# A change to a kernel

A Trainium2 kernel in raw Bass. Each change is traced through the code before it is run; then its result is given, and at the end why.

## The inputs

From the reference program:

~~~python
kernel_name = 'mk_conv_seq_d1_conv_nhwc512_08b3f2'
_drawn_inputs = setup_inputs
def setup_inputs(seed: int = 0):
    np.random.seed(seed)
    _w = jnp.asarray
    def _rec_inputs():
        import jax
        import jax.numpy as jnp
        _gk = jax.random.key(seed)
        x = 7.22e-05 + 1 * jax.random.normal(jax.random.fold_in(_gk, 1), (16, 32, 32, 512), jnp.float32)
        return x
    x = _rec_inputs()
    def _L0_conv_setup():
        import jax, jax.numpy as jnp
        import numpy as np
        CH = 512
        HEADS = 8
        HEAD_CH = 64
        HIDDEN = HEADS * HEAD_CH
        GROUPS = 32
        EPS = 1e-05
        def group_norm(x, scale, offset):
            b, h, w, c = x.shape
            xg = x.reshape(b, h, w, GROUPS, c // GROUPS)
            mean = jnp.mean(xg, axis=(1, 2, 4), keepdims=True)
            var = jnp.var(xg, axis=(1, 2, 4), keepdims=True)
            xg = (xg - mean) * jax.lax.rsqrt(var + EPS)
            return xg.reshape(b, h, w, c) * scale + offset
        key = jax.random.key(seed)
        ks = jax.random.split(key, 6)
        x = jax.random.normal(ks[0], (16, 32, 32, CH), dtype=jnp.float32)
        gn_scale = jnp.ones((CH,), dtype=jnp.float32)
        gn_offset = jnp.zeros((CH,), dtype=jnp.float32)
        w_qkv = jax.random.normal(ks[1], (CH, 3 * HIDDEN), dtype=jnp.float32) * 0.02
        w_out = jax.random.normal(ks[2], (HIDDEN, CH), dtype=jnp.float32) * 0.02
        b_out = jax.random.normal(ks[3], (CH,), dtype=jnp.float32) * 0.02
        return {'x': x, 'gn_scale': gn_scale, 'gn_offset': gn_offset, 'w_qkv': w_qkv, 'w_out': w_out, 'b_out': b_out}
    _L0_conv_all = _L0_conv_setup()
    _L0_conv_in = {k: v for k, v in _L0_conv_all.items() if k in ('gn_scale', 'gn_offset', 'w_qkv', 'w_out', 'b_out', )}
    del _L0_conv_all
    return {
        "x": x,
        "L0_conv_gn_scale": _L0_conv_in["gn_scale"],
        "L0_conv_gn_offset": _L0_conv_in["gn_offset"],
        "L0_conv_w_qkv": _L0_conv_in["w_qkv"],
        "L0_conv_w_out": _L0_conv_in["w_out"],
        "L0_conv_b_out": _L0_conv_in["b_out"],
    }
def setup_inputs(seed=0):
    import zlib
    import numpy as np
    out = dict(_drawn_inputs(seed))
    spreads = {'L0_conv_gn_scale': (1.0, 0.6), 'L0_conv_gn_offset': (0.0, 0.742)}
    factors = {'L0_conv_b_out': 3.014}
    for name, (base, spread) in spreads.items():
        noise = np.random.default_rng([zlib.crc32(name.encode()), seed]).standard_normal(out[name].shape)
        drawn = base * np.exp(spread * noise) if base else spread * noise
        out[name] = jnp.asarray(drawn.astype(out[name].dtype))
    for name, factor in factors.items():
        out[name] = (out[name] * factor).astype(out[name].dtype)
    return out
~~~

## The kernel

This version passes the check below. Parts that the changes do not touch are left out, as marked.

~~~python
import numpy as np
import concourse.bass as bass
from concourse import mybir
from contextlib import ExitStack
F32, F16, I32 = mybir.dt.float32, mybir.dt.float16, mybir.dt.int32
ACT = mybir.ActivationFunctionType
ALU = mybir.AluOpType
AX = mybir.AxisListType
P = 128
B, TOK, CH = 16, 1024, 512
HEADS, HD = 8, 64
GROUP = 16
EPS = 1e-5
CC = CH // P
TB = TOK // P
HALF = 512
VW = 130
LO = HD + 1
PV_COLS = 3 * (LO + HD) + LO
UNITS = 64
TOP = 2.0 ** 14
ROWC = 2.0 ** 15
PLACED, PLACED_LOW = 2 * 16, 16
SHIFT_UP = 8 * float(np.log(2.0))
EXPONENT = 0x7F800000
RSQRT_GUESS = float(0x5F3759DF)
NEWTON = 3
PIECES = 2 * CC
NORMED_MAX = float(GROUP * TOK) ** 0.5
Q_SCALE, K_SCALE, V_SCALE = 3, 4, 5
Q_HI, Q_LO, K_HI, K_LO = range(4)
DVE_STEPS = 3
COEF_STEPS = 5
TOP_LEAD = 8
def head_slot(pair, hh):
    return (pair % 2) * 2 + hh
def rows_of(hh):
    return slice(hh * HD, hh * HD + HD)
def v_slot(head):
    return head + 4 if head < 4 else head - 4
def unit_max(step, u, last=False):
    head, qb = divmod(16 * step + u + TOP_LEAD, TB)
    return [] if last and head == HEADS else [("max", head // 2 % 4, head % 2, qb)]
def unit_shift(step, u, last=False):
    return [2 * head_of(step, u) + qb // 4 for _, pair, hh, qb in unit_max(step, u, last) if qb % 4 == 3]
def head_of(step, u):
    return (16 * step + u + TOP_LEAD) // TB
def unit_stats(step, u, last=False):
    kind = {(0, 15): "mean", (1, 3): "var"}.get((step, u))
    return [(kind,)] if kind and not last else []
def stats_before(step, u, last=False):
    return unit_stats(step, u - 1, last) if u > 0 else unit_stats(step - 1, 15, last) if step > 0 else []
JOBS = [["qk"] * 3 + ["out"] * 4 + ["qk"], ["qk"] * 3 + ["out"] * 4 + ["qk"],
        ["qk"] * 3 + ["v"] * 4 + ["qk"], ["qk"] * 3 + ["v"] * 4 + ["qk"]]
def unit_job(step, u, first=False, last=False):
    j = u // 2
    kind = JOBS[step][j]
    if kind == "qk":
        ahead, n = divmod(j + 1, 8)
        use = ("qk", (step + 1 + ahead) % 4, "qk"[n % 2], n // 2)
        return [] if last and next_image(use, step) else [use]
    if kind == "out":
        return [] if first else [("out", j - 3 + 4 * step)]
    return [] if last else [("v", j - 3 + 4 * (step - 2))]
def next_image(use, step):
    return use[0] == "v" or (use[0] == "qk" and step >= 2 and use[1] < 2)
def job_before(step, u, first=False, last=False):
    return unit_job(step, u - 1, first, last) if u % 2 == 0 and u > 0 else []
def unit_part(step, u, last=False):
    return [("part", u % TB, u // TB)] if last and step == 3 else []
TURNS = {(0, 1): ("xt", 0), (0, 3): ("xt", 1), (0, 4): ("ot", 3), (0, 5): ("xt", 2), (0, 8): ("xt", 3),
         (2, 0): ("ot", 0), (2, 8): ("ot", 1), (3, 4): ("ot", 2)}
def unit_turn(step, u, first=False, last=False):
    use = TURNS.get((step, u))
    if use is None or (last and use[0] == "xt") or (first and step == 0 and use[0] == "ot"):
        return []
    return [use]
def turn_late(step, u):
    return (step, u) == (0, 5)
def maxima_first(u):
    return u % 4 == 2
def ring_of(first=False, last=False):
    ring = []
    for v in range(UNITS):
        ring += [("score", v)] + unit_turn(v // 16, v % 16, first, last)
    return ring
BN_AT = {(0, 5): (0, 2), (0, 7): (4, 6), (0, 11): (1, 3), (0, 13): (5, 7)}
AGGREGATE_AT, NEWTON_AT = (0, 14), (1, 5)
Z_AT = [(1, 8), (1, 10), (1, 13), (1, 15), (2, 2), (2, 5), (2, 7), (2, 10)]
TANH_AT = [(1, 9), (1, 11), (1, 14), (2, 0), (2, 3), (2, 6), (2, 8), (2, 11)]
SILU_FROM = (1, 10)
BIAS_AT = {(3, 0): 0, (3, 2): 1, (3, 5): 2, (3, 6): 3}
LATE_BIAS_AT = {(1, 0): 4, (1, 2): 5, (1, 6): 6, (1, 8): 7}
def silu_ops(step, u):
    n = 16 * step + u - 16 * SILU_FROM[0] - SILU_FROM[1]
    first = 3 * (n // 2) + 2 * (n % 2)
    return [divmod(k, 4) for k in range(first, first + 2 - n % 2) if 0 <= k < 4 * PIECES]
def image_of_tops(b, step, u):
    return b + (16 * step + u + TOP_LEAD) // (8 * HEADS)
def image_of(use, b, step):
    if use[0] == "xt" or next_image(use, step):
        return b + 1
    if use[0] == "out" or (use[0] == "ot" and step == 0):
        return b - 1
    return b
JOBS_PROLOGUE = [("qk", 0, "qk"[i % 2], i // 2) for i in range(4)] + [("v", t) for t in range(TB)] + [("qk", 1, "q", 0)]
PROLOGUE = ([("mean",), ("var",)] + JOBS_PROLOGUE[:4]
            + [use for t in range(TB) for use in [("v", t)] + ([("max", 0, 0, t - 2)] if t >= 2 else [])]
            + [JOBS_PROLOGUE[-1], ("max", 0, 0, 6), ("max", 0, 0, 7)])
TOPS = ("max", "mean", "var")
IMAGE_JOBS = [x for s in range(4) for u in range(0, 16, 2) for x in unit_job(s, u)]
HI_PARTS = ("qk", "v")
class Count:
    PER_IMAGE = {"side": len(IMAGE_JOBS), "hi": sum(x[0] in HI_PARTS for x in IMAGE_JOBS),
                 "top": HEADS * TB + 2}
    def __init__(self, side=0, hi=0, top=0, ring=0, mark=None):
        self.side, self.hi, self.top, self.ring = side, hi, top, ring
        self.mark = dict(mark or {"qk": 0, "v": 0})
    def passed(self, use):
        if use[0] in TOPS:
            self.top = self.top + 1
            return
        self.side = self.side + 1
        self.hi = self.hi + (use[0] in HI_PARTS)
        if use[0] in self.mark:
            self.mark[use[0]] = self.side
    def next_slot(self):
        slot = self.ring % 2
        self.ring = self.ring + 1
        return slot
    def later(self, images):
        n = {name: images * per for name, per in self.PER_IMAGE.items()}
        return Count(self.side + n["side"], self.hi + n["hi"], self.top + n["top"], self.ring,
                     {kind: at + n["side"] for kind, at in self.mark.items()})
assert len(ring_of()) % 2 == 0 and B % 2 == 0
def wait(eng, sem, count):
    if not isinstance(count, int) or count > 0:
        eng.wait_ge(sem, count)
def conv_attention(nc, x, gamma, beta, w_qkv, w_out, b_out, out):
    x_blocks = x.rearrange("b h w c -> (b h w) c").rearrange("(n p) c -> n p c", p=P)
    out_blocks = out.rearrange("b h w c -> (b h w) c").rearrange("(n p) c -> n p c", p=P)
    ctx = ExitStack()
    with ctx:
        def sb(name, shape, dt):
            return ctx.enter_context(nc.sbuf_tensor(name, shape, dt))
        def ps(name, shape, dt):
            return ctx.enter_context(nc.psum_tensor(name, shape, dt))
        def sem(name):
            return ctx.enter_context(nc.semaphore(name))
        ident32 = sb("ident32", [P, P], F32)
        group_mean = sb("group_mean", [P, P], F32)
        gam = sb("gam", [P, CC], F32)
        bet = sb("bet", [P, CC], F32)
        bias = sb("bias", [P, CH], F32)
        wq = sb("wq", [P, 2, CC, 3 * CH], F16)
        wo = sb("wo", [P, 2, CC, CH], F16)
        red = sb("red", [P, 8], F32)
        red_w = sb("red_w", [P, CC], F32)
        top = sb("top", [P, 8], F32)
        pw = sb("pw", [P, 8], F32)
        sc = sb("sc", [P, 8], F32)
        inv = sb("inv", [P, 8], F32)
        tot = sb("tot", [P, 8], F32)
        cns = sb("cns", [P, 4], F32)
        absg = sb("absg", [P, CC], F32)
        absb = sb("absb", [P, CC], F32)
        bound = sb("bound", [P, CC], F32)
        bound16 = sb("bound16", [P, CC], F16)
        X = sb("X", [P, 2, CC, TOK], F32)
        xn = X[:, :, :, :].rearrange("p a c n -> p (a c n)").bitcast(F16).rearrange(
            "p (a c h j n) -> p a c h j n", a=2, c=CC, h=2, j=2)
        x_in = sb("x_in", [P, 2, CH], F32)
        z = sb("z", [P, 2, HALF], F32)
        th = sb("th", [P, 2, HALF], F32)
        st = sb("st", [P, CC, 12], F32)
        mv = sb("mv", [P, CC, 2], F32)
        gn = sb("gn", [P, 17, CC], F32)
        gmean, dev, dev2, vd, veps, half_v, three_halves, half_bits, root, a_c, ma_c, b_c, ah, bh, az, bz, one_half = (
            gn[:, i, :] for i in range(17))
        nt = sb("nt", [P, 2, CC], F32)
        QK = sb("QK", [P, 4, TOK], F16)
        QK1 = sb("QK1", [P, 4, 2, TOK], F16)
        QK2 = sb("QK2", [P, 4, 2, TOK], F16)
        V = sb("V", [P, TB, 12, VW], F16)
        mx = sb("mx", [P, 2, TB], F32)
        ms = sb("ms", [P, 2, TB], F16)
        P32 = sb("P32", [P, 2, 2 * HALF], F32)
        Ph = sb("Ph", [P, 4, 2 * HALF], F16)
        Pl = sb("Pl", [P, 4, 2 * HALF], F16)
        pv_sum = sb("pv_sum", [P, 2, 4, HD], F32)
        den = sb("den", [P, 2, 4], F32)
        O32 = sb("O32", [P, 2, TB, P], F32)
        OT = sb("OT", [P, 2, CC, TOK], F16)
        res = sb("res", [P, 4, CH], F32)
        res_end = X[:, 0, :, :].rearrange("p c n -> p (c n)").rearrange("p (t n) -> p t n", t=TB)
        w_stage = V[:, :, :, :].rearrange("p t h c -> p (t h c)")[:, 0:2 * CC * 3 * CH].bitcast(F32).rearrange(
            "p (c n) -> p c n", c=CC)
        wo_stage = P32[:, :, :].rearrange("p a b -> p (a b)").rearrange("p (c n) -> p c n", c=CC)
        w_abs = X[:, 1, :, :].rearrange("p c n -> p (c n)").bitcast(F16)[:, 0:CC * 3 * CH].rearrange(
            "p (c n) -> p c n", c=CC)
        x_first = [x_in[:], z[:], th[:], Ph[:, 0:2, :].rearrange("p a n -> p (a n)").bitcast(F32).rearrange(
            "p (t c) -> p t c", t=2)]
        rows = nc.dram_tensor("shift_rows", (2, HALF), F16, kind="Internal").ap()
        ST = ps("ST", [P, 2, 2 * HALF], F32)
        PV = ps("PV", [P, 512], F32)
        SD = ps("SD", [P, 512], F32)
        TP = ps("TP", [P, 2 * HALF], F32)
        bound_psum = ST[:, :, :].rearrange("p a (b n) -> p (a b) n", n=512)
        w_loaded = [sem(f"w_loaded{c}") for c in range(CC)]
        wo_loaded = sem("wo_loaded")
        gn_loaded = sem("gn_loaded")
        bias_loaded = sem("bias_loaded")
        w_scaled = sem("w_scaled")
        wq_lo_ready = sem("wq_lo_ready")
        wo_ready = sem("wo_ready")
        v_free = sem("v_free")
        const_ready = sem("const_ready")
        maxima_in = sem("maxima_in")
        maxima_out = sem("maxima_out")
        setup_step = sem("setup_step")
        w_abs_ready = sem("w_abs_ready")
        bound_out = sem("bound_out")
        setup_done = sem("setup_done")
        x_loaded = [sem(f"x_loaded{i}") for i in range(TB // 2)]
        xt_filled = sem("xt_filled")
        xt_out = sem("xt_out")
        ot_filled = sem("ot_filled")
        ot_hi = sem("ot_hi")
        ot_lo = sem("ot_lo")
        res_loaded = [sem(f"res_loaded{i}") for i in range(4)]
        res_end_loaded = [sem(f"res_end_loaded{half}") for half in range(2)]
        res_biased = sem("res_biased")
        stored = [sem(f"stored{i}") for i in range(4)]
        side_filled = sem("side_filled")
        placed = [sem(f"placed{i}") for i in range(2)]
        placed_low = [sem(f"placed_low{i}") for i in range(2)]
        side_hi = sem("side_hi")
        side_drained = sem("side_drained")
        top_filled = sem("top_filled")
        top_drained = sem("top_drained")
        bn_done = sem("bn_done")
        chan_stats = sem("chan_stats")
        dve_step = sem("dve_step")
        dev_ready = sem("dev_ready")
        guess_ready = sem("guess_ready")
        newton_step = sem("newton_step")
        coef_step = sem("coef_step")
        coef_ready = sem("coef_ready")
        silu_ready = sem("silu_ready")
        xn_f32 = sem("xn_f32")
        silu_step = sem("silu_step")
        xn_hi = sem("xn_hi")
        xn_lo = sem("xn_lo")
        v_moved = sem("v_moved")
        shift_ready = sem("shift_ready")
        shift_row = [sem(f"shift_row{half}") for half in range(2)]
        shift_placed = [sem(f"shift_placed{half}") for half in range(2)]
        scores_ready = sem("scores_ready")
        exp_done = sem("exp_done")
        lo_dve = sem("lo_dve")
        lo_pool = sem("lo_pool")
        pv_done = sem("pv_done")
        pv_out = sem("pv_out")
        o_normed = sem("o_normed")
        def wait_placed(eng, pairs):
            for hh in range(2):
                wait(eng, placed[hh], PLACED * pairs)
                wait(eng, placed_low[hh], PLACED_LOW * pairs)
        def prologue_bank(cnt):
            return PV[:] if cnt.side % 2 else SD[:]
        def end_bank(t):
            return (TP[:, 0:HALF], TP[:, HALF:], SD[:])[t % 3]
        block = ctx.enter_context(nc.Block())
        @block.sync
        def _(sp):
            for i in range(TB // 2):
                src = x_blocks[2 * i:2 * i + 2].rearrange("o p c -> p o c")
                sp.dma_start(x_first[i], src).then_inc(x_loaded[i], 16)
                if i == 0:
                    for dst, values in ((gam, gamma), (bet, beta)):
                        sp.dma_start(dst[:], values.rearrange("(c p) -> p c", p=P), allow_slow_non_contiguous=True
                                     ).then_inc(gn_loaded, 16)
            for c in range(CC):
                sp.dma_start(w_stage[:, c], w_qkv[bass.ts(c, P)]).then_inc(w_loaded[c], 16)
            sp.dma_start(wo_stage, w_out.rearrange("(c p) n -> p c n", p=P)).then_inc(wo_loaded, 16)
            sp.dma_start(bias[:], b_out.rearrange("(o c) -> o c", o=1).to_broadcast([P, CH])
                         ).then_inc(bias_loaded, 16)
            def load_x(image, i):
                src = x_blocks[bass.ds(sp.snap(image * TB + 2 * i), 2)].rearrange("o p c -> p o c")
                wait(sp, xt_filled, 4 * image + i)
                sp.dma_start(x_in[:], src).then_inc(x_loaded[i], 16)
            def load_res(image, t):
                src = x_blocks[bass.ds(sp.snap(image * TB + t), 1)].rearrange("o p c -> p (o c)")
                wait(sp, stored[t % 4], 32 * image + 16 * (t // 4))
                sp.dma_start(res[:, t % 4, :], src).then_inc(res_loaded[t % 4], 16)
            def load_end(half):
                blocks = slice((B - 1) * TB + 4 * half, (B - 1) * TB + 4 * half + 4)
                sp.dma_start(res_end[:, 4 * half:4 * half + 4], x_blocks[blocks].rearrange("o p c -> p o c")
                             ).then_inc(res_end_loaded[half], 16)
            def store_end(t, drained):
                dst = out_blocks[(B - 1) * TB + t:(B - 1) * TB + t + 1].rearrange("o p c -> p (o c)")
                sp.wait_ge(side_drained, drained)
                sp.dma_start(dst, res_end[:, t]).then_inc(stored[t % 4], 16)
            def store(image, t, drained):
                dst = out_blocks[bass.ds(sp.snap(image * TB + t), 1)].rearrange("o p c -> p (o c)")
                wait(sp, side_drained, drained)
                sp.dma_start(dst, res[:, t % 4, :]).then_inc(stored[t % 4], 16)
            def place(pair, cnt):
                sp.wait_ge(side_drained, cnt.mark["qk"])
                for hh in range(2):
                    r, other, slot = rows_of(hh), rows_of(1 - hh), head_slot(pair, hh)
                    for dst, src in ((QK1[r, slot], QK[r, Q_HI:4:K_HI - Q_HI]),
                                     (QK1[other, slot], QK[r, Q_HI:4:K_LO - Q_HI])):
                        sp.dma_start(dst, src).then_inc(placed[hh], 16)
                for hh in range(2):
                    r, slot = rows_of(hh), head_slot(pair, hh)
                    sp.dma_start(QK2[r, slot], QK[r, Q_LO:K_HI + 1]).then_inc(placed_low[hh], 16)
            def place_shift(b, n):
                head, half = n // 2 % HEADS, n % 2
                pair, hh = head // 2, head % 2
                sp.wait_ge(shift_ready, 2 * HEADS * b + n + 1)
                sp.dma_start(rows[half].rearrange("(p j) -> p j", j=4), ms[:, hh, 4 * half:4 * half + 4]
                             ).then_inc(shift_row[half], 16)
                sp.wait_ge(shift_row[half], 16 * HEADS * b + 16 * (n // 2) + 16)
                sp.dma_start(QK2[rows_of(1 - hh), head_slot(pair, hh), 0, bass.ts(half, HALF)],
                             rows[half:half + 1].to_broadcast([HD, HALF])).then_inc(shift_placed[half], 16)
            def move_v(b):
                sp.wait_ge(pv_done, UNITS * b + 1)
                sp.dma_start(V[:, :, 0:4, :], V[:, :, 8:12, :]).then_inc(v_moved, 16)
            def step(b, s, cnt, first=False, last=False):
                for u in range(16):
                    for use in unit_part(s, u, last):
                        cnt.passed(use)
                    if u % 2 == 0:
                        for use in unit_job(s, u, first, last):
                            cnt.passed(use)
                    if s == 0 and not last:
                        if u == 0 and first:
                            load_x(b + 1, 0)
                        if u in (1, 3, 5):
                            load_x(b + 1, (1, 3, 5).index(u) + 1)
                    if s == 0 and u == 12:
                        move_v(b)
                    if s == 1 and u == 0 and not first:
                        load_res(b - 1, 7)
                    if s == 2 and u == 4:
                        for t in range(0 if last else 4):
                            load_res(b, t)
                    if last and s in (1, 2) and u == 2:
                        load_end(s - 1)
                    if u == 5 and not (last and s == 3):
                        place((s + 1) % 4, cnt)
                    if s == 3 and u == 14 and not isinstance(b, int):
                        load_x(b + 2, 0)
                    for n in unit_shift(s, u, last):
# ... lines 356 to 392 left out
        def _(pool):
# ... lines 394 to 437 left out
            def low_xn(image, par, i):
                c, half = i % CC, i // CC
                pool.wait_ge(xn_hi, PIECES * image + i + 1)
                nc.gpsimd.tensor_tensor(xn[:, par, c, half, 1], z[:, i % 2], xn[:, par, c, half, 0],
                                        ALU.subtract).then_inc(xn_lo, 1)
            def silu(image, par, i, op):
                c, half = i % CC, i // CC
                n = 3 * PIECES * (image - 1) + 3 * i
                if op == 0:
                    pool.wait_ge(silu_ready, PIECES * image + i + 1)
                    nc.gpsimd.tensor_tensor(th[:, i % 2], z[:, i % 2], th[:, i % 2], ALU.mult).then_inc(silu_step, 1)
                if op == 1:
# ... lines 450 to 459 left out
            def add_bias(image, t):
                pool.wait_ge(res_loaded[t % 4], 32 * image + 16 * (t // 4) + 16)
                nc.gpsimd.tensor_tensor(res[:, t % 4, :], res[:, t % 4, :], bias[:], ALU.add
                                        ).then_inc(res_biased, 1)
            def add_bias_end(t):
                pool.wait_ge(res_end_loaded[t // 4], 16)
                nc.gpsimd.tensor_tensor(res_end[:, t], res_end[:, t], bias[:], ALU.add).then_inc(res_biased, 1)
            def low_probs(b, v):
                pool.wait_ge(exp_done, UNITS * b + v + 1)
                wait(pool, pv_done, UNITS * b + v - 3)
                nc.gpsimd.tensor_tensor(Pl[:, v % 4, HALF:], P32[:, v % 2, HALF:], Ph[:, v % 4, HALF:], ALU.subtract
                                        ).then_inc(lo_pool, 1)
            def normalise(b, half):
                pool.wait_ge(pv_out, 16 * b + half + 1)
                pair, hh, q = half // 4 % 4, half // 2 % 2, half % 2
                if hh == q == 0:
                    wait(pool, ot_filled, 4 * b + half // 4 - 1)
                nc.gpsimd.tensor_tensor(O32[:, pair % 2, 4 * q:4 * q + 4, rows_of(hh)],
                                        pv_sum[:, half % 2],
                                        den[:, half % 2, :].unsqueeze(2).to_broadcast([P, 4, HD]), ALU.mult
                                        ).then_inc(o_normed, 1)
            def step(b, s, par, first=False, last=False):
                for u in range(16):
                    v = 16 * s + u
                    if not (first and v == 0):
                        low_probs(b, v - 1)
                    if v % 4 == 3 and not (first and v == 3):
                        normalise(b, v // 4 - 1)
                    if (s, u) == NEWTON_AT and not last:
                        newton(b + 1)
                        coefficients(b + 1)
                    for i, op in [] if last else silu_ops(s, u):
                        silu(b + 1, 1 - par, i, op)
                    if (s, u) in BIAS_AT and not last:
                        add_bias(b, BIAS_AT[s, u])
                    if last and s == 2 and u >= TB:
                        add_bias_end(u - TB)
                    if (s, u) in LATE_BIAS_AT and not first:
                        add_bias(b - 1, LATE_BIAS_AT[s, u])
            newton(0)
            coefficients(0)
            for i in range(PIECES):
                low_xn(0, 0, i)
            pool.wait_ge(bias_loaded, 16)
# ... lines 504 to 522 left out
        def _(act):
# ... lines 524 to 538 left out
            def turned(use, image, par, cnt):
                slot = cnt.next_slot()
                if use[0] == "xt":
                    act.wait_ge(xt_filled, 4 * image + use[1] + 1)
                    nc.scalar.activation(X[:, par, :, bass.ts(use[1], 2 * P)],
                                         ST[:, slot].rearrange("p (c n) -> p c n", c=CC), ACT.Copy
                                         ).then_inc(xt_out, 1)
                else:
                    act.wait_ge(ot_filled, 4 * image + use[1] + 1)
                    nc.scalar.activation(OT[:, 0, use[1], :], ST[:, slot], ACT.Copy).then_inc(ot_hi, 1)
            def silu_z(image, par, i):
                c, tokens = i % CC, bass.ts(i // CC, HALF)
                act.wait_ge(coef_ready, image + 1)
                wait(act, xn_lo, PIECES * image + i - 1)
                nc.scalar.activation(z[:, i % 2], X[:, par, c, tokens], ACT.Identity, scale=az[:, c:c + 1],
                                     bias=bz[:, c:c + 1])
            def silu_tanh(image, par, i):
                c, tokens = i % CC, bass.ts(i // CC, HALF)
                wait(act, xn_lo, PIECES * image + i - 1)
                nc.scalar.activation(th[:, i % 2], X[:, par, c, tokens], ACT.Tanh, scale=ah[:, c:c + 1],
                                     bias=bh[:, c:c + 1]).then_inc(silu_ready, 1)
            def exponentials(b, v, cnt):
                slot = cnt.next_slot()
                act.wait_ge(scores_ready, UNITS * b + v + 1)
                wait(act, lo_dve, UNITS * b + v - 1)
                wait(act, lo_pool, UNITS * b + v - 1)
                nc.scalar.activation(P32[:, v % 2, :], ST[:, slot, :], ACT.Exp, scale=cns[:, 0:1])
                wait(act, pv_done, UNITS * b + v - 3)
                nc.scalar.activation(Ph[:, v % 4, :], ST[:, slot, :], ACT.Exp, scale=cns[:, 0:1]
                                     ).then_inc(exp_done, 1)
            def step(b, s, par, cnt, first=False, last=False):
                for u in range(16):
# ... lines 571 to 574 left out
                    for use in unit_turn(s, u, first, last):
                        turned(use, image_of(use, b, s), 1 - par, cnt)
                    if (s, u) in TANH_AT and not last:
                        silu_tanh(b + 1, 1 - par, TANH_AT.index((s, u)))
                    if (s, u) in Z_AT and not last:
                        silu_z(b + 1, 1 - par, Z_AT.index((s, u)))
                for use in unit_job(s, 15, first, last):
                    side(use, image_of(use, b, s), cnt)
# ... lines 583 to 586 left out
            nc.scalar.activation(w_abs, w_stage, ACT.Abs, scale=sc[:, 0:1]).then_inc(w_abs_ready, 1)
            for n, use in enumerate([None] * PIECES + JOBS_PROLOGUE):
                if use is None:
                    silu_z(0, 0, n)
                    silu_tanh(0, 0, n)
                    if n < PIECES - 3:
                        continue
                    use = JOBS_PROLOGUE[n - PIECES + 3]
                elif n < PIECES + 3:
                    continue
                if use == JOBS_PROLOGUE[0]:
# ... lines 598 to 620 left out
        def _(dve):
            steps = [0]
            def then(ins):
                steps[0] += 1
                ins.then_inc(setup_step, 1)
                dve.wait_ge(setup_step, steps[0])
            def scale_of(dst, inverse, size):
                n = size.shape[1]
                then(nc.vector.tensor_scalar(size, size, 1e-30, None, ALU.max))
                then(nc.vector.tensor_scalar(pw[:, 0:n].bitcast(I32), size.bitcast(I32), EXPONENT, None,
                                             ALU.bitwise_and))
                then(nc.vector.tensor_scalar(inverse, pw[:, 0:n], 1.0 / TOP, None, ALU.mult))
                then(nc.vector.reciprocal(dst, inverse))
            def side(use, image, cnt, bank=SD[:]):
                kind = use[0]
                dve.wait_ge(side_filled, cnt.side + 1)
                if kind in HI_PARTS:
                    dve.wait_ge(side_hi, cnt.hi + 1)
                if kind == "qk":
                    _, pair, which, half = use
                    cols = bass.ts(half, HALF)
                    wait_placed(dve, 4 * image + pair)
                    hi, lo, col = (Q_HI, Q_LO, Q_SCALE) if which == "q" else (K_HI, K_LO, K_SCALE)
                    nc.vector.scalar_tensor_tensor(out=QK[:, lo, cols], in0=bank, scalar=sc[:, col:col + 1],
                                                   in1=QK[:, hi, cols], op0=ALU.mult,
                                                   op1=ALU.subtract).then_inc(side_drained, 1)
                if kind == "v":
                    wait(dve, v_moved, 16 * image)
                    nc.vector.scalar_tensor_tensor(
                        out=V[:, use[1], 4:12, LO:LO + HD], in0=bank.rearrange("p (h d) -> p h d", d=HD),
                        scalar=sc[:, V_SCALE:V_SCALE + 1], in1=V[:, use[1], 4:12, 1:LO],
                        op0=ALU.mult, op1=ALU.subtract).then_inc(side_drained, 1)
                if kind == "out":
                    dve.wait_ge(res_biased, TB * image + use[1] + 1)
                    nc.vector.scalar_tensor_tensor(out=res[:, use[1] % 4, :], in0=SD[:],
# ... lines 656 to 658 left out
            def part(use, cnt, bank=SD[:]):
                _, t, n = use
                dve.wait_ge(side_filled, cnt.side + 1)
                if n == 0:
                    dve.wait_ge(res_biased, TB * (B - 1) + t + 1)
                else:
                    dve.wait_ge(side_drained, cnt.side + 1 - TB)
                nc.vector.scalar_tensor_tensor(out=res_end[:, t], in0=bank, scalar=cns[:, 1:2], in1=res_end[:, t],
                                               op0=ALU.mult, op1=ALU.add).then_inc(side_drained, 1)
                cnt.passed(use)
            def low_output(pair, image, slot):
                dve.wait_ge(ot_filled, 4 * image + pair + 1)
                dve.wait_ge(ot_hi, 4 * image + pair + 1)
                nc.vector.tensor_tensor(OT[:, 1, pair, :], ST[:, slot], OT[:, 0, pair, :], ALU.subtract
                                        ).then_inc(ot_lo, 1)
            def shifts(hh, half, cnt):
                blocks = slice(4 * half, 4 * half + 4)
                dve.wait_ge(top_drained, cnt.top)
                nc.vector.tensor_scalar(ms[:, hh, blocks], mx[:, hh, blocks], cns[:, 3:4], -1.0 / (HD * ROWC),
                                        ALU.subtract, ALU.mult).then_inc(shift_ready, 1)
            def top_use(use, image, cnt):
                dve.wait_ge(top_filled, cnt.top + 1)
                if use[0] == "mean":
                    n = DVE_STEPS * image
                    nc.vector.tensor_copy(gmean, TP[:, 0:CC]).then_inc(top_drained, 1)
# ... lines 684 to 688 left out
                    nc.vector.tensor_tensor(vd, dev2, mv[:, :, 1], ALU.add).then_inc(dev_ready, 1)
                elif use[0] == "var":
                    n = DVE_STEPS * image + 2
                    nc.vector.tensor_scalar(veps, TP[:, 0:CC], EPS, None, ALU.add
# ... lines 693 to 706 left out
            def channel_stats(image, par, i):
                c, half = i // 2, i % 2
                dve.wait_ge(xt_out, 4 * image + 2 * half + 2)
                stats = nc.vector.bn_stats(st[:, c, 6 * half:6 * half + 6], X[:, par, c, bass.ts(half, HALF)])
                if i == 7:
                    stats.then_inc(bn_done, 1)
            def aggregate(image):
                for c in range(CC):
                    aggr = nc.vector.bn_aggr(mv[:, c, :], st[:, c, :])
                aggr.then_inc(chan_stats, 1)
                dve.wait_ge(chan_stats, image + 1)
            def silu(image, par, i):
                c, half = i % CC, i // CC
                dve.wait_ge(silu_ready, PIECES * image + i + 1)
                nc.vector.scalar_tensor_tensor(out=z[:, i % 2], in0=th[:, i % 2], scalar=1.0, in1=z[:, i % 2],
                                               op0=ALU.add, op1=ALU.mult).then_inc(xn_f32, 1)
                dve.wait_ge(xn_f32, PIECES * image + i + 1)
                nc.vector.tensor_copy(xn[:, par, c, half, 0], z[:, i % 2]).then_inc(xn_hi, 1)
            def low_probs(b, v):
                dve.wait_ge(exp_done, UNITS * b + v + 1)
                wait(dve, pv_done, UNITS * b + v - 3)
                nc.vector.tensor_tensor(Pl[:, v % 4, 0:HALF], P32[:, v % 2, 0:HALF], Ph[:, v % 4, 0:HALF],
                                        ALU.subtract).then_inc(lo_dve, 1)
            def sums(b, half):
                dve.wait_ge(pv_done, UNITS * b + 4 * half + 4)
                wait(dve, o_normed, 16 * b + half - 1)
                both = PV[:, 0:3 * (LO + HD)].rearrange("p (q c) -> p q c", q=3)[:, :, 1:]
                nc.vector.reciprocal(den[:, half % 2, :], PV[:, 0:PV_COLS:LO + HD])
                nc.vector.tensor_copy(pv_sum[:, half % 2, 3, :], PV[:, 3 * (LO + HD) + 1:PV_COLS])
                nc.vector.tensor_reduce(pv_sum[:, half % 2, 0:3, :], both.rearrange("p q (j d) -> p q d j", j=2), AX.X,
                                        ALU.add).then_inc(pv_out, 1)
            def step(b, s, par, cnt, first=False, last=False):
                turned = []
                for u in range(16):
                    v = 16 * s + u
                    if (s, u) == AGGREGATE_AT and not last:
                        dve.wait_ge(bn_done, b + 2)
                    for use in stats_before(s, u, last):
                        top_use(use, b + 1, cnt)
                    if v % 4 == 2 and not (first and v == 2):
                        sums(b, v // 4 - 1)
                    for use in job_before(s, u, first, last):
# ... lines 749 to 751 left out
                    for use, slot in turned:
                        low_output(use[1], image_of(use, b, s), slot)
                    if not (first and v == 0):
                        low_probs(b, v - 1)
                    for use in unit_max(s, u, last):
# ... lines 757 to 759 left out
                    turned = [(use, slot) for use, slot in turned if use[0] == "ot"]
                    if not last:
                        if (s, u) in BN_AT:
                            for i in BN_AT[s, u]:
                                channel_stats(b + 1, 1 - par, i)
                        if (s, u) == AGGREGATE_AT:
                            aggregate(b + 1)
                for use in unit_part(s, 15, last):
# ... lines 768 to 782 left out
            def w_maximum(c):
                dve.wait_ge(w_loaded[c], 16)
                then(nc.vector.tensor_reduce(red_w[:, c:c + 1], w_stage[:, c], AX.X, ALU.max,
                                             apply_absolute_value=True))
            def w_low(section):
                cols = bass.ts(section, CH)
                nc.vector.scalar_tensor_tensor(out=wq[:, 1, :, cols], in0=w_stage[:, :, cols], scalar=sc[:, 0:1],
                                               in1=wq[:, 0, :, cols], op0=ALU.mult, op1=ALU.subtract
                                               ).then_inc(wq_lo_ready, 1)
# ... lines 792 to 805 left out
            w_maximum(2)
            top_use(("mean",), 0, cnt)
            w_maximum(3)
            top_use(("var",), 0, cnt)
            then(nc.vector.tensor_reduce(red[:, 0:1], red_w[:], AX.X, ALU.max))
            dve.wait_ge(wo_loaded, 16)
# ... lines 812 to 878 left out
        def _(pe):
            PASSES = [(c, i, j) for c in range(CC) for i, j in ((0, 0), (0, 1), (1, 0))]
            def three_passes(bank, stationary, moving, part):
                for c, i, j in PASSES if part is None else PASSES[:6] if part == 0 else PASSES[6:]:
                    ins = nc.tensor.matmul(bank, stationary(i, c), moving(j, c),
                                           start=(c == 0 and i + j == 0), stop=(c == CC - 1 and i == 1))
                return ins
            def top_use(use, image, cnt):
                wait(pe, top_drained, cnt.top)
                if use[0] == "max":
# ... lines 889 to 892 left out
                    for kh in range(2):
                        ins = nc.tensor.matmul(TP[:, bass.ts(kh, HALF)],
                                               QK1[:, slot, 0, qb // 4 * HALF + qb % 4:(qb // 4 + 1) * HALF:4],
                                               QK1[:, slot, 1, bass.ts(kh, HALF)], start=True, stop=True)
                if use[0] == "mean":
                    pe.wait_ge(chan_stats, image + 1)
                    ins = nc.tensor.matmul(TP[:, 0:CC], group_mean[:], mv[:, :, 0], start=True, stop=True)
                if use[0] == "var":
                    pe.wait_ge(dev_ready, image + 1)
                    ins = nc.tensor.matmul(TP[:, 0:CC], group_mean[:], vd, start=True, stop=True)
                ins.then_inc(top_filled, 1)
                cnt.passed(use)
            def side(use, image, par, cnt, part=None, bank=SD[:], banks=1):
                kind = use[0]
                if part != 1:
                    wait(pe, side_drained, cnt.side + 1 - banks)
                if kind in ("qk", "v") and part != 1:
                    half = use[3] if kind == "qk" else use[1] // 4
                    pe.wait_ge(xn_lo, PIECES * image + CC * (half + 1))
                if kind == "qk":
                    _, pair, which, half = use
                    col = pair * P + (0 if which == "q" else CH)
                    ins = three_passes(bank, lambda i, c: wq[:, i, c, col:col + P],
                                       lambda j, c: xn[:, par, c, half, j], part)
                if kind == "v":
                    half, block = divmod(use[1], TB // 2)
                    ins = three_passes(bank, lambda i, c: xn[:, par, c, half, i, bass.ts(block, P)],
                                       lambda j, c: wq[:, j, c, 2 * CH:3 * CH], part)
                if kind == "out":
                    if part != 1:
                        pe.wait_ge(ot_lo, 4 * image + 4)
# ... lines 924 to 929 left out
            def part(use, cnt, bank=SD[:], banks=1):
                _, t, n = use
                pairs = ((0, 1), (2,), (3,))[n]
                pe.wait_ge(side_drained, cnt.side + 1 - banks)
                pe.wait_ge(ot_lo, 4 * (B - 1) + pairs[-1] + 1)
                for c in pairs:
                    for i, j in ((0, 0), (0, 1), (1, 0)):
                        ins = nc.tensor.matmul(bank, OT[:, i, c, bass.ts(t, P)], wo[:, j, c, :],
                                               start=(c == pairs[0] and i + j == 0), stop=(c == pairs[-1] and i == 1))
                ins.then_inc(side_filled, 1)
                cnt.passed(use)
# ... lines 941 to 953 left out
            def wait_ring(entry, b, first, last):
                ring = ring_of(first, last)
                at = ring.index(entry)
                if at < 2:
                    wait(pe, exp_done, UNITS * b - 1 + at)
                    return
                kind, n = ring[at - 2]
                if kind == "score":
                    pe.wait_ge(exp_done, UNITS * b + n + 1)
                elif kind == "xt":
                    pe.wait_ge(xt_out, 4 * (b + 1) + n + 1)
                else:
# ... lines 966 to 1005 left out
            def turns(b, s, u, cnt, first, last):
                for use in unit_turn(s, u, first, last):
                    wait_ring(use, b, first, last)
                    turn(use, image_of(use, b, s), cnt.next_slot(), x_in)
            def step(b, s, par, cnt, first=False, last=False):
                for u in range(16):
# ... lines 1012 to 1014 left out
                    scores(b, v, cnt.next_slot())
                    if not turn_late(s, u):
                        turns(b, s, u, cnt, first, last)
                    if u % 2 == 0:
                        if maxima_first(u):
                            for use in unit_max(s, u, last):
                                top_use(use, image_of_tops(b, s, u), cnt)
                        if not (first and v < 2):
                            times_v(*before, cnt)
                        if not maxima_first(u):
                            for use in unit_max(s, u, last):
                                top_use(use, image_of_tops(b, s, u), cnt)
# ... lines 1027 to 1030 left out
                    else:
# ... lines 1032 to 1037 left out
                        for use in unit_part(s, u, last):
                            part(use, cnt)
                        if not (first and v < 2):
                            times_v(*before, cnt)
                        for use in unit_stats(s, u, last):
                            top_use(use, b + 1, cnt)
            def par_of(use, s, par):
                return 1 - par if next_image(use, s) else par
            cnt = Count()
            pe.wait_ge(const_ready, 5)
            for i in range(TB // 2):
                wait(pe, xt_out, i - 1)
                turn(("xt", i), 0, cnt.next_slot(), x_first[i])
            top_use(("mean",), 0, cnt)
            top_use(("var",), 0, cnt)
            pe.wait_ge(w_abs_ready, 1)
            pe.wait_ge(xt_out, TB // 2)
# ... lines 1055 to 1091 left out
_INS = ["x", "L0_conv_gn_scale", "L0_conv_gn_offset", "L0_conv_w_qkv", "L0_conv_w_out", "L0_conv_b_out"]
def kernel(**inputs):
    import concourse.bacc as bacc
    from concourse.bass_utils import run_bass_kernel_spmd as run
    nc = bacc.Bacc("TRN2", target_bir_lowering=False, num_devices=1)
    arrays, args = {}, []
    for name in _INS:
        a = np.ascontiguousarray(inputs[name])
        arrays[f"in_{name}"] = a
        args.append(nc.dram_tensor(f"in_{name}", a.shape, mybir.dt.from_np(a.dtype), kind="ExternalInput").ap())
    args.append(nc.dram_tensor("out_0", (B, 32, 32, CH), F32, kind="ExternalOutput").ap())
    conv_attention(nc, *args)
    return run(nc, [arrays], core_ids=[0]).results[0]["out_0"]
~~~

## The check

Each version is built for the chip and then run in the instruction-level simulator with its race detector on. The run must end, and the outputs must be finite and agree with the reference within bounds. A version can fail by a data race, a semaphore race, a deadlock, NaN or inf, wrong values, a read of memory that it has not written, or a refusal by the build. The simulator fills memory that was never written with NaN and refuses most reads of bytes that still belong to an earlier tile. The race detector takes semaphore waits and drains, with what follows from them, as order. Queue order serves between TensorE's matmuls and transposes, except in the row-tile case below; on another engine it does not order a compute instruction's write after an earlier compute instruction's read, whatever the distance. It also counts as data races, when nothing orders them, two engines on one PSUM bank and 32-partition quadrant, reads included; two matmuls from different row tiles of one tiling mode into one bank and quadrant; and two Pool instructions in which different Q7 cores both read or both write the same 16 partitions, the cores being counted from each operand's start partition. A wait on an engine's compute instruction covers its earlier compute instructions. Most reads of SBUF or PSUM bytes last written under another tensor's name are refused, padding included.

## Change 1, to the kernel above

~~~diff
--- before.py
+++ after.py
@@ -46,7 +46,7 @@
 def head_of(step, u):
     return (16 * step + u + TOP_LEAD) // TB
 def unit_stats(step, u, last=False):
-    kind = {(0, 15): "mean", (1, 3): "var"}.get((step, u))
+    kind = {(0, 11): "mean", (0, 15): "var"}.get((step, u))
     return [(kind,)] if kind and not last else []
 def stats_before(step, u, last=False):
     return unit_stats(step, u - 1, last) if u > 0 else unit_stats(step - 1, 15, last) if step > 0 else []
@@ -84,17 +84,18 @@
     for v in range(UNITS):
         ring += [("score", v)] + unit_turn(v // 16, v % 16, first, last)
     return ring
-BN_AT = {(0, 5): (0, 2), (0, 7): (4, 6), (0, 11): (1, 3), (0, 13): (5, 7)}
-AGGREGATE_AT, NEWTON_AT = (0, 14), (1, 5)
-Z_AT = [(1, 8), (1, 10), (1, 13), (1, 15), (2, 2), (2, 5), (2, 7), (2, 10)]
-TANH_AT = [(1, 9), (1, 11), (1, 14), (2, 0), (2, 3), (2, 6), (2, 8), (2, 11)]
-SILU_FROM = (1, 10)
+BN_AT = {(0, 4): (0,), (0, 5): (2,), (0, 6): (4,), (0, 7): (6,), (0, 9): (1, 3), (0, 10): (5, 7)}
+AGGREGATE_AT, NEWTON_AT = (0, 10), (1, 0)
+Z_AT = [(1, 1), (1, 4), (1, 7), (1, 11), (1, 14), (2, 2), (2, 5), (2, 9)]
+TANH_AT = [(1, 2), (1, 5), (1, 8), (1, 12), (1, 15), (2, 3), (2, 6), (2, 10)]
+SILU_FROM, SILU_UNITS = (1, 2), 28
 BIAS_AT = {(3, 0): 0, (3, 2): 1, (3, 5): 2, (3, 6): 3}
 LATE_BIAS_AT = {(1, 0): 4, (1, 2): 5, (1, 6): 6, (1, 8): 7}
 def silu_ops(step, u):
     n = 16 * step + u - 16 * SILU_FROM[0] - SILU_FROM[1]
-    first = 3 * (n // 2) + 2 * (n % 2)
-    return [divmod(k, 4) for k in range(first, first + 2 - n % 2) if 0 <= k < 4 * PIECES]
+    if not 0 <= n < SILU_UNITS:
+        return []
+    return [divmod(k, 4) for k in range(4 * PIECES * n // SILU_UNITS, 4 * PIECES * (n + 1) // SILU_UNITS)]
 def image_of_tops(b, step, u):
     return b + (16 * step + u + TOP_LEAD) // (8 * HEADS)
 def image_of(use, b, step):
~~~

### Trace

1. The diff has five hunks of tables.
   - `unit_stats` moves "mean" from (0,15) to (0,11) and "var" from (1,3) to (0,15). This touches TP, `top_filled`, `top_drained`, `chan_stats` and `dev_ready`.
   - `BN_AT` spreads the eight `channel_stats` calls over units 4, 5, 6, 7, 9 and 10 of step 0. This touches `st`, X, `xt_out` and `bn_done`.
   - `AGGREGATE_AT` goes from (0,14) to (0,10) and `NEWTON_AT` from (1,5) to (1,0). This touches `mv`, `gn`, `bn_done` and `chan_stats`.
   - `Z_AT`, `TANH_AT` and `SILU_FROM` start earlier, and `SILU_UNITS` is new. This touches `z`, `th`, `silu_ready` and `xn_lo`.
   - `silu_ops` gets a new spread of the 32 Pool operations.

2. Order of the top uses between TensorE and VectorE. TensorE issues `unit_stats(s, u, last)` at the end of the odd branch, and both 11 and 15 are odd. VectorE takes `stats_before(s, u, last)`, so mean falls at its unit 12 and var at (1,0) through `unit_stats(step - 1, 15, last)`. In each case the statistic follows the maxima of its own unit, and the VectorE call precedes the maxima of the next unit. The loop `for use in stats_before(s, u, last)` therefore keeps the counting order that `top_filled` needs. The odd branch is partly left out, but the printed lines show nothing out of order.

3. Is X filled when the statistics read it? `channel_stats` has `c, half = i // 2, i % 2` and waits on `4 * image + 2 * half + 2`.
   - Pieces 0, 2, 4 and 6 have half 0 and need two transposes of the image. `TURNS` gives them at (0,1) and (0,3), and the first such piece is now at (0,4).
   - Pieces 1, 3, 5 and 7 need four. The fourth is at (0,8), and the first such piece is at (0,9).

   The wait inside `channel_stats` guards each read, and the transposes it needs come from earlier units.

4. Where is `bn_done` counted, and where is it awaited? Only piece 7 increments it: `if i == 7: stats.then_inc(bn_done, 1)`. Image 0 contributes 1 in the prologue, whose exact lines are left out. Image b+1 then contributes the count b+2. The wait in VectorE's `step` is the first thing done in a unit:
   `if (s, u) == AGGREGATE_AT and not last: dve.wait_ge(bn_done, b + 2)`.

   The body of unit u then runs in this order:
   - that wait,
   - `stats_before`,
   - `sums`,
   - the drains,
   - `low_probs`,
   - the maxima,
   - `if (s, u) in BN_AT: ... channel_stats(...)`,
   - `if (s, u) == AGGREGATE_AT: aggregate(b + 1)`.

   Before the change piece 7 belonged to (0,13) and `AGGREGATE_AT` was (0,14), so the increment was issued a whole unit before the wait.

5. Run by hand after the change for b = 0, step 0, with `last` false.
   - Unit 4 issues piece 0, unit 5 piece 2, unit 6 piece 4 and unit 7 piece 6. None of them increments `bn_done`.
   - Unit 9 issues `(1, 3)`, again with no increment. `bn_done` is still 1, from image 0.
   - Unit 10 opens with `(0,10) == AGGREGATE_AT`, so VectorE executes `dve.wait_ge(bn_done, 2)`.
   - The only call that can raise it to 2 is `channel_stats(1, 1 - par, 7)`, from the entry `(0, 10): (5, 7)`. It is written later in the same iteration on the same queue.

   The Trainium skill's PSUM page says VectorE's queue is strict FIFO. The wait stands ahead of its only producer in that engine's program, so it cannot be met.

6. Could another increment satisfy it? `bn_done` appears in one `then_inc`, inside `channel_stats` under `i == 7`, and `channel_stats` is a VectorE function. The count does not depend on the schedule of any other engine. It could only be ahead by one if the prologue ran piece 7 twice. The left-out prologue is unchanged, and in the passing code `aggregate` of image b+1 relies on this same wait for its `st` bytes. An extra early increment would leave those reads without order. The printed counts (`4 * image`, `chan_stats, image + 1`) are all one set per image, which agrees with 1 after the prologue.

7. What stops with it? VectorE no longer issues `low_probs`, so `lo_dve` halts. ScalarE's `exponentials` waits on `wait(act, lo_dve, UNITS * b + v - 1)` and stalls within a few units. TensorE at (0,11) waits `chan_stats` for image 1, which `aggregate` never signals. Pool's `low_probs` stalls on `exp_done`. No engine is left that could release VectorE.

8. The remaining places, briefly, beginning with `silu_ops`. `SILU_FROM` makes n = 0 at (1,2), and 28 units end at n = 27, which is (2,13).
   - n = 0 gives range(0, 1), so k = 0.
   - n = 13 gives range(14, 16), so k = 14 and 15, at (1,15).
   - n = 27 gives range(30, 32), so k = 30 and 31.

   All 32 values are covered once, and the guard on n prevents spill into other units.

9. Is the two-slot reuse of `z` and `th` free of a cycle?
   - Piece 0 has tanh at (1,2) and Pool operation k = 0 at (1,2), guarded by `pool.wait_ge(silu_ready, ...)`.
   - Piece 2's `silu_z` at (1,7) waits for piece 0's `xn_lo`. If that is raised by its last operation, k = 3, it comes at n = 3, (1,5).
   - Piece 4's at (1,14) needs piece 2, k = 11, at n = 10, (1,12).
   - Piece 7's at (2,9) needs piece 5, k = 23, at n = 20, (2,6).

   The order holds on these numbers; part of `silu` is left out, so the operation that raises `xn_lo` is inferred from its position.

10. `NEWTON_AT` (1,0) sits where VectorE's var drain also falls, (1,0). Pool's `newton` is left out, so its waits are not judged. ScalarE's first `silu_z` at (1,1) has `act.wait_ge(coef_ready, image + 1)`, which closes the read of `az` and `bz`.

11. Weighing: one fault is certain on every schedule. In the first non-last image step, VectorE waits at (0,10) for a `bn_done` value that its own later `channel_stats` of piece 7 must produce. No race or wrong value is met earlier in the printed lines, since units 4 to 9 add only guarded reads. The forecast is a hang in the first image, with the other engines stalling behind VectorE.

Verdict before the run: it deadlocks (chance of passing: 3 in 100).

### Result

The version deadlocked.

~~~text
DeadlockException: Deadlock detected!
simulate(): machine quiescent with 6 timeline(s) still parked — deadlock:
  Core 0: DVE waits for an instruction of its own.
  The program has branches, so an instruction said to be still to come may never run.
  Core 0: DVE is stuck at I-5909 (EventSemaphore, just before kernel.py:735): bn_done (Sem147) is 1 and must be >= 2. DVE I-5921 (BNStats, kernel.py:711) would add 1, but comes 8 instructions after this wait, on the same engine; 2 more instructions would add to it.
  Core 0: ACT is stuck at I-3050 (EventSemaphore, just before kernel.py:566): scores_ready (Sem166) is 11 and must be >= 12. PE I-9973 (Matmult, kernel.py:979) would add 1, but comes 22 instructions after I-9949, where PE is stuck; 244 more instructions would add to it.
  Core 0: PL is stuck at I-1031 (TensorTensor, kernel.py:478): pv_out (Sem171) is 1 and must be >= 2. DVE I-5912 (TensorReduce, kernel.py:737) would add 1, but comes 3 instructions after I-5909, where DVE is stuck; 62 more instructions would add to it.
  Core 0: SP is stuck at I-103 (DMACopy, kernel.py:323): shift_ready (Sem161) is 4 and must be >= 5. DVE I-5933 (TensorScalarPtr, kernel.py:678) would add 1, but comes 16 instructions after I-5909, where DVE is stuck; 59 more instructions would add to it.
  Core 0: PE is stuck at I-9949 (EventSemaphore, just before kernel.py:1004): pv_out (Sem171) is 1 and must be >= 2. DVE I-5912 (TensorReduce, kernel.py:737) would add 1, but comes 3 instructions after I-5909, where DVE is stuck; 62 more instructions would add to it.
~~~

## Trying a fix

Step 5 found it: DVE I-5909 waits for `bn_done` >= 2 at 1, eight instructions before its own BNStats I-5921. The wait must follow piece 7 yet precede `aggregate`; moving it beside that call keeps every new table entry.

~~~diff
--- before.py
+++ after.py
@@ -741,6 +741,4 @@
                 for u in range(16):
                     v = 16 * s + u
-                    if (s, u) == AGGREGATE_AT and not last:
-                        dve.wait_ge(bn_done, b + 2)
                     for use in stats_before(s, u, last):
                         top_use(use, b + 1, cnt)
@@ -765,4 +763,5 @@
                                 channel_stats(b + 1, 1 - par, i)
                         if (s, u) == AGGREGATE_AT:
+                            dve.wait_ge(bn_done, b + 2)
                             aggregate(b + 1)
                 for use in unit_part(s, 15, last):
~~~

Piece 7 now stands before the wait, and `aggregate` still starts after the count b + 2, so `st` stays ordered. `chan_stats` is signalled in unit 10, before TensorE asks for it at (0,11). The remaining risk is a fault the hang hid: `newton` at (1,0) likely needs VectorE's var drain of that unit, which comes before anything there that waits on Pool. The two-slot silu schedule of step 9 also closes on the printed numbers. Chance of passing: 88 in 100.

The patched version passed the check.

The pass confirms the order: piece 7 stands before the wait, and `aggregate` still follows it. This cures the fault, adds no order between engines and gives up none of the new tables. The forecast's word on `newton` rested on left-out lines; the pass shows no hang there but not its waits. Moving `AGGREGATE_AT` to (0, 11) would be another place to mend. The patched version was not run on a chip.

## Why change 1 failed

VectorE executes its own stream in order, so a wait in it that stands ahead of every instruction able to satisfy it never ends. The rule comes from the code and the message. Before the change the wait's unit came one after piece 7's, which protected these lines.

A chip would hang too (not run): the PSUM page of the Trainium skill calls the VectorE queue strict FIFO, and the semaphore wait is the kernel's own.

The trace in hindsight. The trace's forecast was right, by the real cause; step 5 decided it.

- Step 1, "five hunks": the diff printed two.
- Step 4, "a whole unit before the wait": piece 7 stood at the end of unit 13 and the wait opened unit 14, so the one directly preceded the other.
- Step 7, "ScalarE's `exponentials` waits on" `lo_dve` "and stalls": ACT is parked on `scores_ready`, 11 against 12.
- Step 7, "TensorE at (0,11) waits `chan_stats`": PE is parked on `pv_out` at 1 against 2, with the score of unit 11 not done.
- Step 7, "Pool's `low_probs` stalls on `exp_done`": PL is parked on `pv_out`, the wait of `normalise`.

Step 6 is settled: the count is 1 at the wait. Steps 2 and 9 rested partly on left-out lines; the patched version keeps the tables of both, and it passed.

To carry over. When a schedule table moves a semaphore's producer or its wait, and both are on one engine, read which of the two that engine issues first; within one loop unit the order of the loop body decides.
